# A change to a kernel

A Trainium2 kernel in raw Bass. Each change is traced through the code before it is run; then its result is given, and at the end why.

## The inputs

The reference program's inputs, by name, type and shape:

~~~text
x: float32 [16, 128, 1024]
ctx_4096: float32 [16, 128, 1024]
g_xattn: float32 [1]
g_ffn: float32 [1]
L0_xattn_weight: float32 [128, 128, 3]
L0_ffn_gate_w: float32 [1024, 8]
L0_ffn_up_w: float32 [1024, 2048]
L0_ffn_down_w: float32 [2048, 1024]
L0_ffn_fc1_w: float32 [1024, 512]
L0_ffn_fc2_w: float32 [512, 1024]
L0_ffn_expert_w: float32 [512, 512]
L0_ffn_ln_gamma: float32 [1024]
L0_ffn_ln_beta: float32 [1024]
~~~

## The kernel

This version passes the check below. Parts that the changes do not touch are left out, as marked.

~~~python
from contextlib import ExitStack
import concourse.bass as bass
from concourse import mybir
ALU = mybir.AluOpType
ACT = mybir.ActivationFunctionType
AX = mybir.AxisListType
F32 = mybir.dt.float32
F16 = mybir.dt.float16
BF16 = mybir.dt.bfloat16
I32 = mybir.dt.int32
P = 128
LN_EPS = 1e-5
COS_EPS = 1e-8
LOG_ACT = 10
LOG_W = 14
LAT_SHIFT = -15
HID_SHIFT = -45
WX, WG, WF1, WUP, W2E, WDN = range(6)
LO, HI = 0, 1
GROUP = 42
ORDER = [*(c for i in range(42) for c in (i, 43 + i, 86 + i)), 42, 85]
def flamingo_block(nc, x, ctx, g_xattn, g_ffn, w_xattn, w_gate, w_up, w_down, w_fc1, w_fc2,
                   w_expert, ln_gamma, ln_beta, out):
    B, C, T = x.shape
    IT = w_up.shape[1]
    LT = w_fc1.shape[1]
    NE = w_gate.shape[2]
    KB = T // P
    LAT = LT * P
    BB = 4
    NB = B // BB
    TOK = BB * C
    UT = LT + IT
    HALF = T // 2
    PAIR = TOK // 2
    G = 3
    NR = 4
    NSLOT = NR + G
    NT = T // P
    CTX = (NT + 1) * P
    D = B * T + 16
    S_IN = 16 * 2 * G
    T_ORDER = (2, 0, 1)
    with ExitStack() as es:
        def sb(name, shape, dt):
            return es.enter_context(nc.sbuf_tensor(name, shape, dt))
        def ps(name, shape):
            return es.enter_context(nc.psum_tensor(name, shape, F32))
        def sem(name):
            return es.enter_context(nc.semaphore(name))
        pair_dram = nc.dram_tensor("pair_scratch", (UT, P, 2 * KB * P), F16, kind="Internal").ap()
        sim_dram = nc.dram_tensor("sim_scratch", (G, D), F32, kind="Internal").ap()
        big = sb("big", [P, IT * T], F32)
        def up_raw(it):
            return big[:, it * T:(it + 1) * T].rearrange("p (k i) -> p k i", k=KB)
        dn = big[:, :].bitcast(F16).rearrange("p (c s h) -> p c s h", c=IT, s=2)
# ... lines 57 to 67 left out
        hid = sb("hid", [P, IT * TOK], F32)
# ... lines 69 to 83 left out
        ET = work[:, :, :].rearrange("p a (b l) -> p (a b) l", b=2)
# ... lines 85 to 95 left out
        scr = [scr_a[:, 0:T], scr_hid]
        f_b = [f_buf[:, :], hid[:, 5 * T:6 * T + 2]]
        U = [u_buf[:, :, :].bitcast(F16).rearrange("p g (s t) -> p g s t", s=2),
             lgb[:, 0:G * T].bitcast(F16).rearrange("p (g s t) -> p g s t", g=G, s=2)]
        U_first = [u_buf[:, :, :], lgb[:, 0:G * T].rearrange("p (g t) -> p g t", g=G)]
        S_first = [[sides_a[:, :], y[:, :], side_a[:, :]], [hid[:, (2 + k) * T:(3 + k) * T] for k in range(G)],
                   [big[:, (5 + k) * T:(6 + k) * T] for k in range(G)]]
        S_block = ([sides_a[:, :], y[:, :], scr[0]], [side_a[:, :], ring_f[:, 3, :], ring_f[:, 2, :]])
# ... lines 104 to 116 left out
        nmx = sb("nmx", [P, IT], F32)
        fro = sb("fro", [P, LT + IT], F32)
        amr = sb("amr", [P, 8], F32)
        wexp = sb("wexp", [P, 8], I32)
# ... lines 121 to 138 left out
        psR = ps("psR", [P, T])
        psP = ps("psP", [P, G, HALF])
        psM = ps("psM", [P, 512])
        up_bank = [psS[:, 0:512], psS[:, 512:1024], psR[:, 0:512], psR[:, 512:1024]]
        turn_bank = [psP[:, 2, :], psM[:, :]]
        norm_at = {WX: psP[:, 2, 8:10], WF1: psM[:, 500:501], WUP: psM[:, 0:IT], W2E: psM[:, 501:502],
                   WDN: psP[:, 2, 1:2]}
        def slot(t):
            s = t % NSLOT
            return ring[:, s] if s < NR else slot_u[:, s - NR]
        const_rdy = sem("const_rdy")
        small_in, g_in, gb_in = sem("small_in"), sem("g_in"), sem("gb_in")
        e_in, f2_in, f1_in = sem("e_in"), sem("f2_in"), sem("f1_in")
        upraw_in = [sem(f"upraw_in{k}") for k in range(IT // 2)]
        dnraw_in = [sem(f"dnraw_in{k}") for k in range(IT)]
        x_in = [sem(f"x_in{k}") for k in range(BB - 1)]
        x_first_in = [sem(f"x_first_in{k}") for k in range(BB)]
        ctx_in = sem("ctx_in")
        ctx_first_in = [sem(f"ctx_first_in{k}") for k in range(BB)]
        sim_in = [sem(f"sim_in{k}") for k in range(2)]
        sim_first = [sem(f"sim_first{k}") for k in range(BB)]
        simrow_out, edge_out = sem("simrow_out"), sem("edge_out")
        ring_in = [sem(f"ring_in{k}") for k in range(NR)]
        slot_out = [sem(f"slot_out{k}") for k in range(NSLOT)]
        out_done = sem("out_done")
        tanh_rdy = sem("tanh_rdy")
        amax_rdy, amax_all, scale_rdy = sem("amax_rdy"), sem("amax_all"), sem("scale_rdy")
        wx_hi, wx_rdy, gate_hi, gate_w_rdy = sem("wx_hi"), sem("wx_rdy"), sem("gate_hi"), sem("gate_w_rdy")
        w2_done, w2_out, w2_rdy, w2_sq = sem("w2_done"), sem("w2_out"), sem("w2_rdy"), sem("w2_sq")
        w2_hi, w2_lo = sem("w2_hi"), sem("w2_lo")
        fc1_hi, fc1_rdy = sem("fc1_hi"), sem("fc1_rdy")
        stg_hi, stg_rdy = sem("stg_hi"), sem("stg_rdy")
        dn_sq, dn_hi = sem("dn_sq"), sem("dn_hi")
        dn_rdy = [sem(f"dn_rdy{k}") for k in range(2)]
        prod1, prod0, prod_used = sem("prod1"), sem("prod0"), sem("prod_used")
# ... lines 174 to 179 left out
        p_done, comb = sem("p_done"), sem("comb")
        xn_rdy, tr_done, xt_hi, xt_rdy = sem("xn_rdy"), sem("tr_done"), sem("xt_hi"), sem("xt_rdy")
        xp_hi, xp_rdy, turn_begun, turned = sem("xp_hi"), sem("xp_rdy"), sem("turn_begun"), sem("turned")
        home_rdy = sem("home_rdy")
        up_done, up_evac = sem("up_done"), sem("up_evac")
        relu_rdy, sq_hid, h_hi, h_rdy = sem("relu_rdy"), sem("sq_hid"), sem("h_hi"), sem("h_rdy")
        l_hi = sem("l_hi")
        gate_done, rw_rdy = sem("gate_done"), sem("rw_rdy")
        s_done, r_done, s_evac, r_evac = sem("s_done"), sem("r_done"), sem("s_evac"), sem("r_evac")
        y_nrm, y_fin = sem("y_nrm"), sem("y_fin")
        r_half, nrm_half, fin_half = sem("r_half"), sem("nrm_half"), sem("fin_half")
        EARLY = NSLOT - NR
        W2_SPLIT = {5: (0, 1), 6: (1, 2), 9: (2, 3), 11: (3, 4)}
        DN_SQUARE = {t: (t - 2,) for t in range(2, IT)}
        DN_SQUARE[5] += (IT - 2,)
        DN_SQUARE[7] += (IT - 1,)
        SCALE_T = 16
        DN_SPLIT = {17: (0, 3), 18: (3, 6), 19: (6, 9)}
        DN_LATE = range(9, IT)
        DN_POOL = [5, 8, 11, 14]
        DN_DVE = [c for c in range(IT) if c not in DN_POOL]
        SIM_T = (3, 6, 9, 12)
        COS_T = 13
        X_T = 8
        XATTN_AT, XATTN_FIRST = (5, 0, 0, 0), (8, 12, 10, 6)
        def dn_lo_done(c):
            return (dn_rdy[1], DN_POOL.index(c) + 1) if c in DN_POOL else (dn_rdy[0], DN_DVE.index(c) + 1)
        def out_of(t):
            return slot_out[t % NSLOT], 16 * (t // NSLOT + 1)
        def sims_loads(m, j):
            if isinstance(m, int) and m == 0:
                return S_IN
            return S_IN * m if j == 0 else S_IN * (G * m - G + j)
        def x_loads(m, j):
            return 16 * (2 * m - 1 + j // (BB - 1)) if j % (BB - 1) == 0 else 16 * m
        def s_of(m, j):
            return S_first[j % 3] if isinstance(m, int) and m == 0 else S_block[min(j, 1)]
        def s_sem(m, j):
            return sim_first[j] if isinstance(m, int) and m == 0 else sim_in[min(j, 1)]
        def b_of(m, j):
            return j % 2 if isinstance(m, int) and m == 0 else 0
        def dn_raw(c):
            if c < IT - 2:
                return big[:, (c + 2) * T:(c + 3) * T]
            return lgb[:, LT * TOK + (c - IT + 2) * T:LT * TOK + (c - IT + 3) * T]
        block = es.enter_context(nc.Block())
        @block.sync
        def _(sp):
            def ahead(value):
                return value if isinstance(value, int) else sp.snap(sp.to_reg(value))
            def load_x(m, j):
                sp.dma_start(x_buf[j], x[bass.ds(BB * m + j, 1)].rearrange("o p t -> p (o t)"))\
                    .then_inc(x_in[j % (BB - 1)], 16)
            def store_out(n, j):
                sp.wait_ge(y_fin, ahead(BB * n + j + 1))
                sp.dma_start(out[bass.ds(BB * n + j, 1)].rearrange("o p t -> p (o t)"), y[:, :])\
                    .then_inc(out_done, 16)
            def load_ctx(m, j):
                q = BB * m + j
                if j > 0:
                    sp.wait_ge(prod_used, ahead(2 * q))
                sp.dma_start(scr_a[:, :], ctx[bass.ds(q, 1)].rearrange("o p t -> p (o t)"))\
                    .then_inc(ctx_in, 16)
            def store_sims(m):
                sp.wait_ge(simo_rdy, ahead(m + 1))
                for g, k in ((0, 0), (1, 1), (2, 0)):
                    row = sim_dram[g][bass.ds(BB * T * m + (1 if g == 0 else 0), BB * T)]
                    sp.dma_start(row.rearrange("(j p i) -> p j i", j=BB, p=P), simo[:, k])\
                        .then_inc(simrow_out, 16)
            def load_sims(m, j):
                rows = sim_dram[:, bass.ds((BB * m + j) * T, T)]
                for k, ends in enumerate((slice(0, 2), slice(0, 3, 2), slice(1, 3))):
                    sp.dma_start(s_of(m, j)[k][0:G * GROUP, :],
                                 rows.rearrange("(a g) t -> a g t", a=1).broadcast_to([GROUP, G, T]))\
                        .then_inc(s_sem(m, j), 16)
                    sp.dma_start(s_of(m, j)[k][G * GROUP:, :], rows[ends, :]).then_inc(s_sem(m, j), 16)
            def sims_used(m, j):
                q = BB * m + j
                by_vector, by_pool = ahead(2 * (q - BB) + 2), ahead(q - BB + 1)
                sp.wait_ge(f_lo_v, by_vector)
                sp.wait_ge(f_lo_p, by_pool)
            def turn(m, j):
                sp.wait_ge(xp_rdy, ahead(BB * (m - 1) + j + 1))
                sp.sem_inc(turn_begun, 1)
                sp.dma_start_transpose(xT[:, :, :, P * j:P * j + P].rearrange("p k s t -> p (k s) t"),
                                       x_pair.rearrange("p k s i -> p (k s i)")).then_inc(turned, 16)
            def load_tile(t):
                sp.dma_start(ring_f[:, t % NR, :].bitcast(F16), pair_dram[t]).then_inc(ring_in[t % NR], 16)
            def store_tile(t):
                sp.dma_start(pair_dram[t], slot(t).rearrange("p s k i -> p (s k i)"))\
                    .then_inc(slot_out[t % NSLOT], 16)
            def load_dn(c):
                sp.dma_start(dn_raw(c), w_down[P * c:P * c + P, :]).then_inc(dnraw_in[c], 16)
            def first_up_half():
                sp.wait_ge(p_done, 2 * BB)
                for c in (IT - 2, IT - 1):
                    load_dn(c)
                for it in range(IT):
                    sp.wait_ge(stg_rdy, it + 1)
                    store_tile(LT + it)
                    if it >= 2:
                        load_dn(it - 2)
                    if it == 2:
                        sp.wait_ge(tr_done, 2 * BB)
                        load_ctx(1, 0)
                        sp.wait_ge(w2_done, LT)
                        load_x(1, 0)
                    for j in range(1, BB):
                        if it == SIM_T[j]:
                            load_ctx(1, j)
                store_sims(1)
                first_sims(1)
                sp.wait_ge(w2_rdy, LT)
                load_x(1, 1)
            def first_sims(m):
                summed, stored, left = ahead(2 * BB * (m + 1)), ahead(48 * (m + 1)), ahead(16 * BB * (m - 1))
                sp.wait_ge(prod_used, summed)
                sp.wait_ge(simrow_out, stored)
                if not (isinstance(m, int) and m == 1):
                    sp.wait_ge(out_done, left)
                load_sims(m, 0)
            def up_half(n, phase_a):
                m = n + 1
                for t in range(NR, UT):
                    sp.wait_ge(up_done, ahead(UT * n + t - NR + 1))
                    load_tile(t)
                    if t == NR:
                        store_out(n - 1, BB - 1)
                        if phase_a:
                            load_ctx(m, 0)
                            sp.wait_ge(home_rdy, ahead(BB * n))
                            for j in range(2):
                                load_x(m, j)
                    if phase_a:
                        for j in range(1, BB):
                            if t == SIM_T[j] + 1:
                                load_ctx(m, j)
                        if t == COS_T + 3:
                            store_sims(m)
                            first_sims(m)
            def down_half(n, phase_a, first=False):
                m = n + 1
                for j in range(BB):
                    if not phase_a:
                        if j > 0:
                            store_out(n, j - 1)
                        continue
                    q = BB * m + j
                    if j == 0:
                        tiles, rows = ahead(UT * m), ahead(IT * m)
                        sp.wait_ge(up_done, tiles)
                        sp.wait_ge(h_rdy, rows)
                        if first:
                            for s in range(NR):
                                sp.wait_ge(slot_out[s], 16 * ((UT - 1 - s) // NSLOT + 1))
                        load_x(m, 2)
                        load_sims(m, 1)
                    else:
                        if j < BB - 1:
                            sims_used(m, j)
                            load_sims(m, j + 1)
                        store_out(n, j - 1)
                    if first and j == 0:
                        for k, done in enumerate((DN_DVE, DN_POOL)):
                            sp.wait_ge(dn_rdy[k], len(done))
                        sp.dma_start(gam, ln_gamma.rearrange("(a h) -> a h", a=1).broadcast_to([P, T]))\
                            .then_inc(gb_in, 16)
                        sp.dma_start(bet, ln_beta.rearrange("(a h) -> a h", a=1).broadcast_to([P, T]))\
                            .then_inc(gb_in, 16)
                    if j == 1:
                        sp.wait_ge(home_rdy, ahead(q - BB))
                        load_x(m, BB - 1)
                    if j == BB - 1:
                        load_tile(1)
                        sims_used(m, j)
                        for t in range(2, NR):
                            load_tile(t)
                        sp.wait_ge(home_rdy, ahead(q - BB))
                        load_tile(0)
                    turn(m, j)
            def load_up(k):
                sp.dma_start(big[:, 2 * k * T:(2 * k + 2) * T], w_up[:, 2 * k:2 * k + 2].rearrange("p a t -> p (a t)"))\
                    .then_inc(upraw_in[k], 16)
# ... lines 363 to 403 left out
        def _(pool):
            def products(m, j):
                q = BB * m + j
                pool.wait_ge(ctx_in, 16 * (q - BB + 1))
                pool.wait_ge(prod_used, 2 * q - 1)
                pool.tensor_tensor(sides_a[:, :], scr_a[:, 0:T], scr_a[:, P:CTX], ALU.mult)
                pool.drain().then_inc(prod1, 1)
                pool.tensor_tensor(scr_a[:, :], scr_a[:, :], scr_a[:, :], ALU.mult).then_inc(prod0, 1)
            def weigh(m, j):
                first = isinstance(m, int) and m == 0
                q = BB * m + j
                pool.wait_ge(f_rdy, q + 1)
                pool.wait_ge(s_sem(m, j), sims_loads(m, j))
                if first and j >= 2:
                    pool.wait_ge(p_done, 2 * (j - 1))
                if first:
                    for n, k in enumerate(T_ORDER[0:2]):
                        pool.tensor_tensor(U_first[j % 2][:, k, :], f_b[j % 2][:, k:k + T], s_of(m, j)[k],
                                           ALU.mult).then_inc(t_rdy, n + 1)
                    return
                for k in T_ORDER:
                    rows = s_of(m, j)[k]
                    pool.tensor_tensor(rows, f_b[b_of(m, j)][:, k:k + T], rows, ALU.mult).then_inc(t_rdy, 1)
            def f_lo(m, j):
                q, b, k = BB * m + j, b_of(m, j), T_ORDER[0]
                pool.wait_ge(f_hi, G * (q - BB) + 1)
                pool.tensor_tensor(U[b][:, k, 1, :], s_of(m, j)[k], U[b][:, k, 0, :], ALU.subtract)\
                    .then_inc(f_lo_p, 1)
            def finish(n, j):
                pool.wait_ge(y_nrm, BB * n + j + 1)
                pool.tensor_tensor(y[:, :], y[:, :], gam, ALU.mult)
                pool.drain()
                pool.tensor_tensor(y[:, :], y[:, :], home[:, j, :], ALU.add)
                pool.drain().then_inc(y_fin, 1)
            def keep(m, j):
                pool.wait_ge(xn_rdy, BB * m + j + 1)
                pool.tensor_tensor(home[:, j, :], x_buf[j], bet, ALU.add).then_inc(home_rdy, 1)
            def dn_lo(c):
                pool.wait_ge(dn_hi, c + 1)
                pool.tensor_scalar(dn_raw(c), dn_raw(c), wsc[:, WDN:WDN + 1], 1.0, ALU.mult, ALU.mult)
                pool.drain()
                pool.tensor_tensor(dn[:, c, LO, :], dn_raw(c), dn[:, c, HI, :], ALU.subtract)\
                    .then_inc(dn_rdy[1], 1)
            def move_w2(l0, l1):
                for l in range(l0, l1):
                    pool.wait_ge(w2_lo, l + 1)
                    pool.tensor_scalar(w2[:, l, HI, :], hi_tmp[:, l % 2, :], 1.0, 1.0, ALU.mult,
                                       ALU.mult).then_inc(w2_rdy, 1)
# ... lines 452 to 468 left out
            for j in range(BB):
                weigh(0, j)
            def up_half(n, phase_a, first=False):
                m = n + 1
                if not first:
                    finish(n - 1, BB - 1)
                    keep(n, BB - 1)
                if not phase_a:
                    return
                for j in range(BB):
                    products(m, j)
                    if first:
                        move_w2(*((0, 2), (2, 3), (3, 4), (4, 4))[j])
                weigh(m, 0)
                if first:
                    for c in DN_POOL[0:2]:
                        dn_lo(c)
            def down_half(n, phase_a, first=False):
                m = n + 1
                if not phase_a:
                    for j in range(BB - 1):
                        finish(n, j)
                    return
                f_lo(m, 0)
                for j in range(BB):
                    if first and j == 0:
                        for c in DN_POOL[2:]:
                            dn_lo(c)
                    if j < BB - 1:
                        weigh(m, j + 1)
                    if first and j == 0:
                        f_lo(m, 1)
                        pool.wait_ge(gb_in, 32)
                        pool.tensor_scalar(gam, gam, th[:, 1:2], 1.0, ALU.mult, ALU.mult)
                        pool.tensor_scalar(bet, bet, th[:, 1:2], 1.0, ALU.mult, ALU.mult)
                        pool.drain()
                        for k in range(BB):
                            pool.tensor_tensor(home[:, k, :], home[:, k, :], bet, ALU.add)
                        pool.drain()
                    if j > 0:
                        finish(n, j - 1)
                        keep(m, j - 1)
                    if j < BB - 1 and not (first and j == 0):
                        f_lo(m, j + 1)
# ... lines 513 to 520 left out
        def _(act):
            def std(k, q):
                act.wait_ge(var_rdy[k], q + 1)
                act.activation(sd[:, k, 1:2], sd[:, k, 0:1], ACT.Sqrt).then_inc(std_rdy[k], 1)
            def norms(m):
                act.wait_ge(s0_rdy, m + 1)
                act.activation(nrm[:, :, :], s0[:, :, :], ACT.Sqrt).then_inc(nrm_rdy, 1)
            def f_rows(m, j):
# ... lines 529 to 531 left out
                if first:
# ... lines 533 to 536 left out
                    act.activation(f, home[:, j, :], ACT.Identity, bias=rs_x[:, 1, j:j + 1],
                                   scale=rs_x[:, 0, j:j + 1]).then_inc(f_rdy, 1)
                else:
                    act.wait_ge(t_rdy, G * q)
                    act.activation(f, x_buf[j], ACT.Identity, bias=rs[:, LX, 1:2],
                                   scale=rs[:, LX, 0:1]).then_inc(f_rdy, 1)
            def f_his(m, j):
                q, b = BB * m + j, b_of(m, j)
                act.wait_ge(p_done, 2 * q)
                for n, k in enumerate(T_ORDER):
                    act.wait_ge(t_rdy, G * q + n + 1)
                    act.activation(U[b][:, k, 0, :], s_of(m, j)[k], ACT.Copy).then_inc(f_hi, 1)
            def x1_normal(m, j):
                first = isinstance(m, int) and m == 0
                act.wait_ge(rs_rdy[L1], BB * m + j + 1)
                act.activation(scr[j % 2 if first else 0], home[:, j, :] if first else x_buf[j],
                               ACT.Identity, bias=rs[:, L1, 1:2], scale=rs[:, L1, 0:1]).then_inc(xn_rdy, 1)
            def x_hi(m, j):
                act.drain()
                if not (isinstance(m, int) and BB * m + j == BB):
                    act.wait_ge(turned, 16 * (BB * (m - 1) + j))
                act.activation(x_pair[:, :, 0, :], scr[0].rearrange("p (k i) -> p k i", k=KB), ACT.Copy)\
                    .then_inc(xp_hi, 1)
            def first_xt_hi(j, h):
                act.wait_ge(tr_done, 2 * j + h + 1)
                act.activation(xT[:, 4 * h:4 * h + 4, 0, P * j:P * j + P],
                               turn_bank[h].rearrange("p (k t) -> p k t", k=4), ACT.Copy).then_inc(xt_hi, 1)
            def finish(n, j):
                q = BB * n + j
                std(LY, q)
                act.wait_ge(rs_rdy[LY], q + 1)
                act.activation(y[:, :], y[:, :], ACT.Identity, bias=rs[:, LY, 1:2],
                               scale=rs[:, LY, 0:1]).then_inc(y_nrm, 1)
            def take_s(n, j, phase_a):
                act.wait_ge(s_done, BB * n + j + 1)
                if not (isinstance(n, int) and BB * n + j == 0):
                    act.wait_ge(out_done, 16 * (BB * n + j))
                act.activation(y[:, :], psS[:, :], ACT.Copy, scale=c_s).then_inc(s_evac, 1)
            def up_half(n, phase_a, first=False):
                m = n + 1
                for t in range(UT):
                    act.wait_ge(up_done, UT * n + t + 1)
                    bank = up_bank[t % NR]
                    if t < LT:
                        act.activation(lat[:, t, 0, :], bank, ACT.Copy, scale=2.0 ** LAT_SHIFT)\
                            .then_inc(l_hi, 1)
                    else:
                        i = IT * n + t - LT
                        buf = hbuf[:, t % 2, :]
# ... lines 586 to 591 left out
                    if t >= LT:
                        act.wait_ge(sq_hid, i + 1)
                        act.activation(hT[:, t - LT, 0, :], hbuf[:, t % 2, :], ACT.Copy).then_inc(h_hi, 1)
                    if phase_a and t == X_T:
                        std(LX, BB * m)
                        f_rows(m, 0)
                    if phase_a and t == COS_T + first:
                        norms(m)
                    if first:
                        for l in range(*W2_SPLIT.get(t, (0, 0))):
                            w2_split_hi(l)
                        for c in DN_SQUARE.get(t, ()):
                            act.wait_ge(dnraw_in[c], 16)
                            act.activation(psP[:, 0:2, :], dn_raw(c).rearrange("p (h t) -> p h t", h=2), ACT.Square,
                                           accum_out=fro[:, LT + c:LT + c + 1])
                            act.drain().then_inc(dn_sq, 1)
                        for c in range(*DN_SPLIT.get(t, (0, 0))):
                            dn_split_hi(c)
                if first:
                    for s in range(NR, NSLOT):
                        act.wait_ge(slot_out[s], 16 * ((UT - 1 - s) // NSLOT + 1))
                if phase_a:
                    f_his(m, 0)
            def w2_split_hi(l):
                act.wait_ge(scale_rdy, 4)
                if l >= 2:
                    act.wait_ge(w2_rdy, l - 1)
                act.activation(hi_tmp[:, l % 2, :], w2_raw[:, l, :], ACT.Copy, scale=wsc[:, W2E:W2E + 1])\
                    .then_inc(w2_hi, 1)
            def dn_split_hi(c):
                act.wait_ge(scale_rdy, 5)
                if c >= 2:
                    act.wait_ge(*dn_lo_done(c - 2))
                act.activation(dn[:, c, HI, :], dn_raw(c), ACT.Copy, scale=wsc[:, WDN:WDN + 1])\
                    .then_inc(dn_hi, 1)
            def tile_hi(it):
                act.activation(slot(LT + it)[:, 0], up_raw(it), ACT.Copy, scale=wsc[:, WUP:WUP + 1])\
                    .then_inc(stg_hi, 1)
            def down_half(n, phase_a, first=False):
                m = n + 1
                for j in range(BB):
                    if first and j == 0:
                        for c in DN_LATE:
                            dn_split_hi(c)
                    if phase_a:
                        if j < BB - 1:
                            std(LX, BB * m + j + 1)
                            f_rows(m, j + 1)
                        std(L1, BB * m + j)
                        x1_normal(m, j)
                        x_hi(m, j)
                        if j < BB - 1:
                            f_his(m, j + 1)
                    take_s(n, j, phase_a)
                    if phase_a or j < BB - 1:
                        finish(n, j)
                if not phase_a:
                    std(LY, B - 1)
                    act.wait_ge(rs_rdy[LY], B)
                    for h in range(2):
                        yh = y[:, HALF * h:HALF * h + HALF]
                        act.activation(yh, yh, ACT.Identity, bias=rs[:, LY, 1:2], scale=rs[:, LY, 0:1])\
                            .then_inc(nrm_half, 1)
                    for h in range(2):
                        act.wait_ge(fin_half, h + 1)
                        act.dma_start(out[B - 1][:, HALF * h:HALF * h + HALF], y[:, HALF * h:HALF * h + HALF])\
                            .then_inc(out_done, 16)
            def up_square(it):
                act.wait_ge(upraw_in[it // 2], 16)
                act.drain()
                act.activation(squares, up_raw(it), ACT.Square, accum_out=nmx[:, it:it + 1])
            def w2_evac(l):
                act.wait_ge(w2_done, l + 1)
                if l == 2:
                    act.wait_ge(prod_used, 2 * BB)
                act.activation(w2_raw[:, l, :], (psS if l % 2 == 0 else psR)[:, :], ACT.Copy)\
                    .then_inc(w2_out, 1)
            def w2_squares(l):
                act.drain()
                act.activation(squares.rearrange("p k i -> p (k i)"), w2_raw[:, l, :], ACT.Square,
                               accum_out=fro[:, l:l + 1])
                act.drain().then_inc(w2_sq, 1)
            def ctx_squares(j):
                act.wait_ge(prod1, j + 1)
                act.activation(ctx_first[j], ctx_first[j], ACT.Square).then_inc(prod0, 1)
            act.dma_start(g_col[:, 0:1], g_xattn.rearrange("(a b) -> a b", a=1).broadcast_to([P, 1]))\
                .then_inc(g_in, 16)
# ... lines 679 to 747 left out
        def _(dve):
            def half_stats(k, src, h):
                dve.bn_stats(st[:, k, h, :], src[:, HALF * h:HALF * h + HALF])
            def stats(k, src, mvk, sdk, halves=(0, 1)):
                for h in halves:
                    half_stats(k, src, h)
                dve.drain()
                dve.bn_aggr(mvk, st[:, k, :, :].rearrange("p h s -> p (h s)"))
                dve.drain()
                dve.tensor_scalar(sdk[:, 0:1], mvk[:, 1:2], LN_EPS, None, ALU.add).then_inc(var_rdy[k], 1)
# ... lines 758 to 769 left out
            def normalise(k, q, src, scale, halves=(0, 1)):
                stats(k, src, mv[:, k, :], sd[:, k, :], halves)
                scale_bias(k, q, scale, mv[:, k, :], sd[:, k, :], rs[:, k, :])
            def sums(m, j):
                first = isinstance(m, int) and m == 0
                q = BB * m + j
                dve.wait_ge(prod1, q + 1)
                prods = prod_first[j % 2] if first else sides_a[:, :]
                dve.tensor_reduce(s1[:, j, :], prods.rearrange("p (i c) -> p i c", c=P), AX.X, ALU.add)\
                    .then_inc(prod_used, 1)
                dve.wait_ge(prod0, q + 1)
                rows = ctx_first[j] if first else scr_a[:, :]
                dve.tensor_reduce(s0[:, j, :], rows.rearrange("p (i c) -> p i c", c=P), AX.X, ALU.add)\
                    .then_inc(prod_used, 1)
            def cosines(m):
                dve.drain().then_inc(s0_rdy, 1)
                dve.wait_ge(nrm_rdy, m + 1)
                a, b, c = nrm[:, :, :], nt[:, 0], nt[:, 1]
                dve.tensor_scalar(a, a, COS_EPS, None, ALU.max)
                dve.drain()
                dve.reciprocal(b, a)
                dve.drain()
                dve.tensor_tensor(c, s0[:, :, :], b, ALU.mult)
                dve.drain()
                dve.tensor_tensor(a, a, c, ALU.add)
                dve.drain()
                dve.tensor_scalar(a, a, 0.5, COS_EPS, ALU.mult, ALU.max)
                dve.drain()
                dve.tensor_tensor(nt[:, 0, :, 0:NT], nrm[:, :, 0:NT], nrm[:, :, 1:NT + 1], ALU.mult)
                dve.tensor_tensor(nt[:, 1, :, 0:NT], nrm[:, :, 0:NT], nrm[:, :, 0:NT], ALU.mult)
                dve.drain()
                for k in range(2):
                    dve.reciprocal(nt[:, k, :, 0:NT], nt[:, k, :, 0:NT])
                dve.drain()
                if not (isinstance(m, int) and m == 0):
                    dve.wait_ge(simrow_out, 48 * m)
                dve.tensor_tensor(simo[:, 0], s1[:, :, :], nt[:, 0, :, 0:NT], ALU.mult)
                dve.tensor_tensor(simo[:, 1], s0[:, :, 0:NT], nt[:, 1, :, 0:NT], ALU.mult)
                dve.drain().then_inc(simo_rdy, 1)
            def fc1_los(t0, t1):
                for t in range(t0, t1):
                    dve.wait_ge(fc1_hi, t + 1)
                    dve.scalar_tensor_tensor(out=slot(t)[:, 1], in0=fc1_raw[:, t], scalar=wsc[:, WF1:WF1 + 1],
                                             in1=slot(t)[:, 0], op0=ALU.mult, op1=ALU.subtract)\
                        .then_inc(fc1_rdy, 1)
            def f_los(m, j):
                q, b = BB * m + j, b_of(m, j)
                for n, k in enumerate(T_ORDER[1:]):
                    dve.wait_ge(f_hi, G * (q - BB) + n + 2)
                    dve.tensor_tensor(U[b][:, k, 1, :], s_of(m, j)[k], U[b][:, k, 0, :], ALU.subtract)\
                        .then_inc(f_lo_v, 1)
            def weigh_last(j):
                dve.wait_ge(f_rdy, j + 1)
                dve.wait_ge(s_sem(0, j), sims_loads(0, j))
                if j >= 2:
                    dve.wait_ge(p_done, 2 * (j - 1))
                k = T_ORDER[2]
                dve.tensor_tensor(U_first[j % 2][:, k, :], f_b[j % 2][:, k:k + T], s_of(0, j)[k],
                                  ALU.mult).then_inc(t_first, 1)
            def combine(m, j):
                first = isinstance(m, int) and m == 0
                q = BB * m + j
                xr = home[:, j, :] if first else x_buf[j]
                for h in range(2):
                    xh = xr[:, HALF * h:HALF * h + HALF]
                    dve.wait_ge(p_done, 2 * q + h + 1)
                    dve.scalar_tensor_tensor(out=xh, in0=psP[:, h, :], scalar=c_first if first else c_x, in1=xh,
                                             op0=ALU.mult, op1=ALU.add).then_inc(comb, 1)
                dve.drain()
                normalise(L1, q, xr, 2.0 ** LOG_ACT)
            def x_stats(m, j):
                dve.wait_ge(x_in[j % (BB - 1)], x_loads(m, j))
                normalise(LX, BB * m + j, x_buf[j], 2.0 ** LOG_ACT)
# ... lines 843 to 869 left out
            def x_lo(m, j):
                dve.wait_ge(xp_hi, BB * (m - 1) + j + 1)
                dve.tensor_tensor(x_pair[:, :, 1, :], scr[0].rearrange("p (k i) -> p k i", k=KB),
                                  x_pair[:, :, 0, :], ALU.subtract).then_inc(xp_rdy, 1)
            def first_xt_lo(j, h):
                dve.wait_ge(xt_hi, 2 * j + h + 1)
                dst = xT[:, 4 * h:4 * h + 4, :, P * j:P * j + P]
                dve.tensor_tensor(dst[:, :, 1, :], turn_bank[h].rearrange("p (k t) -> p k t", k=4),
                                  dst[:, :, 0, :], ALU.subtract).then_inc(xt_rdy, 1)
            def pow2(lo, hi, src, mult, add):
                dve.tensor_scalar(src, src, 2.0 ** -80, None, ALU.max)
                dve.drain()
                dve.tensor_scalar(wexp[:, lo:hi], src.bitcast(I32), mult, add, ALU.mult, ALU.add)
                dve.drain()
                dve.tensor_scalar(wsc[:, lo:hi].bitcast(I32), wexp[:, lo:hi], -2.0 ** 23,
                                  (254 + LOG_W) * 2.0 ** 23, ALU.mult, ALU.add)
                dve.tensor_scalar(wp[:, lo:hi].bitcast(I32), wexp[:, lo:hi], 2.0 ** 23, None, ALU.mult)
                dve.drain()
            def take_r(n, j):
                q = BB * n + j
                dve.wait_ge(r_done, q + 1)
                dve.wait_ge(s_evac, q + 1)
                dve.scalar_tensor_tensor(out=y[:, :], in0=psR[:, :], scalar=rw[:, j:j + 1], in1=y[:, :],
                                         op0=ALU.mult, op1=ALU.add).then_inc(r_evac, 1)
            def y_stats(n, j):
                dve.drain()
                normalise(LY, BB * n + j, y, 1.0)
# ... lines 897 to 910 left out
            def w2_split_lo(l):
                dve.wait_ge(w2_hi, l + 1)
                dve.scalar_tensor_tensor(out=w2[:, l, LO, :], in0=w2_raw[:, l, :], scalar=wsc[:, W2E:W2E + 1],
                                         in1=hi_tmp[:, l % 2, :], op0=ALU.mult, op1=ALU.subtract)\
                    .then_inc(w2_lo, 1)
            def dn_lo(c):
                dve.wait_ge(dn_hi, c + 1)
                dve.scalar_tensor_tensor(out=dn[:, c, LO, :], in0=dn_raw(c), scalar=wsc[:, WDN:WDN + 1],
                                         in1=dn[:, c, HI, :], op0=ALU.mult, op1=ALU.subtract)\
                    .then_inc(dn_rdy[0], 1)
            def tile_lo(it):
                dve.wait_ge(stg_hi, it + 1)
                dve.scalar_tensor_tensor(out=slot(LT + it)[:, 1], in0=up_raw(it), scalar=wsc[:, WUP:WUP + 1],
                                         in1=slot(LT + it)[:, 0], op0=ALU.mult, op1=ALU.subtract)\
                    .then_inc(stg_rdy, 1)
            def norm_sum(k, c0, c1):
                dve.tensor_reduce(amx[:, k:k + 1], fro[:, c0:c1], AX.X, ALU.add)
                dve.drain().then_inc(amax_rdy, 1)
            def norm_scale(k, turn):
                dve.wait_ge(amax_all, turn)
                dve.tensor_copy(amr[:, k:k + 1], norm_at[k])
                dve.drain()
                pow2(k, k + 1, amr[:, k:k + 1], 2.0 ** -24, 63.5)
            def up_half(n, phase_a, first=False):
                m = n + 1
                for t in range(UT):
                    bank = up_bank[t % NR]
                    if t < LT:
                        dve.wait_ge(l_hi, LT * n + t + 1)
                        dve.scalar_tensor_tensor(out=lat[:, t, 1, :], in0=bank, scalar=2.0 ** LAT_SHIFT,
                                                 in1=lat[:, t, 0, :], op0=ALU.mult, op1=ALU.subtract)\
                            .then_inc(up_evac, 1)
                    else:
                        i = IT * n + t - LT
                        dve.wait_ge(relu_rdy, i + 1)
# ... lines 946 to 948 left out
                        dve.drain().then_inc(sq_hid, 1)
                    for j in range(BB if phase_a else 0):
                        if t == SIM_T[j] + first:
                            sums(m, j)
                    if first and EARLY + t < IT:
                        tile_lo(EARLY + t)
                    if t >= LT:
                        dve.wait_ge(h_hi, i + 1)
                        dve.tensor_tensor(hT[:, t - LT, 1, :], hbuf[:, t % 2, :], hT[:, t - LT, 0, :],
                                          ALU.subtract).then_inc(h_rdy, 1)
                    if phase_a and t == X_T:
                        x_stats(m, 0)
                    if phase_a and t == COS_T + first:
                        cosines(m)
                    if first and t == SCALE_T - 1:
                        dve.wait_ge(dn_sq, IT)
                        norm_sum(WDN, LT, LT + IT)
                    if first and t == SCALE_T:
                        norm_scale(WDN, 5)
                        dve.tensor_scalar(coef[:, 4:5], wp[:, WUP:WUP + 1], wp[:, WUP:WUP + 1],
                                          wp[:, WDN:WDN + 1], ALU.mult, ALU.mult)
                        dve.drain()
                        dve.tensor_scalar(c_s, coef[:, 4:5], 2.0 ** -17, None, ALU.mult)
                        dve.drain().then_inc(scale_rdy, 1)
                    if first:
                        for l in range(*W2_SPLIT.get(t, (0, 0))):
                            w2_split_lo(l)
                        for c in range(*DN_SPLIT.get(t, (0, 0))):
                            if c in DN_DVE:
                                dn_lo(c)
                routing(n)
                if phase_a:
                    f_los(m, 0)
            def down_half(n, phase_a, first=False):
                m = n + 1
                for j in range(BB):
                    if first and j == 0:
                        for c in DN_LATE:
                            if c in DN_DVE:
                                dn_lo(c)
                    if phase_a:
                        if j < BB - 1:
                            x_stats(m, j + 1)
                        combine(m, j)
                        x_lo(m, j)
                        if j < BB - 1:
                            f_los(m, j + 1)
                    if not phase_a and j == BB - 1:
                        last_rows()
                        continue
                    take_r(n, j)
                    y_stats(n, j)
# ... lines 1001 to 1036 left out
            dve.scalar_tensor_tensor(out=wx[:, :, 1, :], in0=wx_raw.rearrange("p (g o) -> p g o", g=G),
                                     scalar=wsc[:, WX:WX + 1], in1=wx[:, :, 0, :], op0=ALU.mult,
                                     op1=ALU.subtract).then_inc(wx_rdy, 1)
            dve.wait_ge(gate_hi, 1)
            dve.scalar_tensor_tensor(out=gate[:, :, NE:2 * NE], in0=gate_raw, scalar=wsc[:, WG:WG + 1],
                                     in1=gate[:, :, 0:NE], op0=ALU.mult, op1=ALU.subtract)\
                .then_inc(gate_w_rdy, 1)
            weigh_last(0)
            weigh_last(1)
# ... lines 1046 to 1085 left out
        def _(pe):
            def norm_over_rows(k, n, turn):
                pe.wait_ge(amax_rdy, turn)
                sums = nmx[:, :] if k == WUP else amx[:, k:k + n]
                pe.matmul(norm_at[k], ones_f[:, :], sums, start=True, stop=True,
                          skip_group_check=True).then_inc(amax_all, 1)
            def xattn(m, j):
                q, b = BB * m + j, b_of(m, j)
                pe.wait_ge(f_lo_v, 2 * (q - BB) + 2)
                pe.wait_ge(f_lo_p, q - BB + 1)
                pe.wait_ge(comb, 2 * q)
                for h in range(2):
                    for k in range(G):
                        for n, (w, v) in enumerate(((0, 0), (0, 1), (1, 0))):
                            mm = pe.matmul(psP[:, h, :], wx[:, k, w, :], U[b][:, k, v, HALF * h:HALF * h + HALF],
                                           start=(k == 0 and n == 0), stop=(k == G - 1 and n == 2))
                    mm.then_inc(p_done, 1)
            def xattn_first(j):
                pe.wait_ge(t_rdy, G * (j + 1))
                pe.wait_ge(t_first, j + 1)
                if j == 0:
                    pe.wait_ge(small_in, 32)
                else:
                    pe.wait_ge(comb, 2 * j)
                for h in range(2):
                    for n, k in enumerate(T_ORDER):
                        mm = pe.matmul(psP[:, h, :], wx_raw[:, P * k:P * k + P],
                                       U_first[j % 2][:, k, HALF * h:HALF * h + HALF], start=(n == 0), stop=(n == G - 1))
                    mm.then_inc(p_done, 1)
            def turn_first(j, h):
                if h == 0:
                    pe.wait_ge(xn_rdy, j + 1)
                if j > 0:
                    pe.wait_ge(xt_rdy, 2 * (j - 1) + h + 1)
                else:
                    pe.wait_ge(scale_rdy, h + 1)
                for k in range(4):
                    mm = pe.transpose(turn_bank[h][:, P * k:P * k + P],
                                      scr[j % 2][:, P * (4 * h + k):P * (4 * h + k) + P], ident[:, :])
                mm.then_inc(tr_done, 1)
            def tile(rows, t, cols):
                for k in range(KB):
                    for a, b in ((0, 0), (0, 1), (1, 0)):
                        mm = pe.matmul(up_bank[t % NR][:, cols], rows[:, a, k, :], xT[:, k, b, cols],
                                       start=(k == 0 and a == 0 and b == 0), stop=(k == KB - 1 and a == 1),
                                       skip_group_check=True)
                return mm
            def first_up_half():
                pe.wait_ge(xt_rdy, 2 * BB)
                for t in range(LT):
                    tile(slot(t), t, slice(PAIR, TOK)).then_inc(up_done, 1)
                    if t == 0:
                        norm_over_rows(WUP, IT, 3)
                norm_over_rows(W2E, 1, 4)
                for t in range(LT, UT):
                    pe.wait_ge(stg_rdy, t - LT + 1)
                    pe.wait_ge(up_evac, t - NR + 1)
                    tile(slot(t), t, slice(0, TOK)).then_inc(up_done, 1)
                    if t == SCALE_T:
                        norm_over_rows(WDN, 1, 5)
                gates(0)
            def up_half(n):
                pe.wait_ge(turned, 16 * BB * n)
                for t in range(UT):
                    pe.wait_ge(ring_in[t % NR], 16 * ((n - 1) * (UT // NR) + t // NR + 1))
                    if t >= NR:
                        pe.wait_ge(up_evac, UT * n + t - NR + 1)
                    else:
                        pe.wait_ge(s_evac if t < 2 else r_evac, BB * n)
                    tile(ring[:, t % NR], t, slice(0, TOK)).then_inc(up_done, 1)
                gates(n)
            def gates(n):
                if not (isinstance(n, int) and n == 0):
                    pe.wait_ge(rw_rdy, n)
                for j in range(BB):
                    c0 = 128 + 2 * NE * j
                    for k in range(KB):
                        pe.matmul(psM[:, c0:c0 + 2 * NE], xT[:, k, 0, P * j:P * j + P], gate[:, k, :],
                                  start=(k == 0), stop=False, skip_group_check=True)
                        mm = pe.matmul(psM[:, c0:c0 + NE], xT[:, k, 1, P * j:P * j + P], gate[:, k, 0:NE],
                                       start=False, stop=(k == KB - 1), skip_group_check=True)
                mm.then_inc(gate_done, 1)
# ... lines 1168 to 1179 left out
            def routed(j, l0, l1, halves=(0, 1)):
                for l in range(l0, l1):
                    for a, b in ((0, HI), (0, LO), (1, HI)):
                        for h in halves:
                            mm = pe.matmul(psR[:, HALF * h:HALF * h + HALF], lat[:, l, a, P * j:P * j + P],
                                           w2[:, l, b, HALF * h:HALF * h + HALF],
                                           start=(l == 0 and a == 0 and b == HI),
                                           stop=(l == LT - 1 and a == 1))
                return mm
            def down_half(n, phase_a, first=False):
                m = n + 1
                for j in range(BB):
                    q = BB * n + j
                    if j == 0:
                        pe.wait_ge(up_evac, UT * (n + 1) - 2)
                        pe.wait_ge(h_rdy, IT * (n + 1) - 2)
                        if first:
                            pe.wait_ge(w2_rdy, LT)
                    else:
                        pe.wait_ge(s_evac, q)
                    done = 0
                    if phase_a:
                        done = (XATTN_FIRST if first else XATTN_AT)[j]
                        shared(j, 0, done, first and j == 0)
                        xattn(m, j)
                    if j == 0:
                        shared(j, done, IT - 2, first)
                        done = IT - 2
                        pe.wait_ge(h_rdy, IT * (n + 1))
                    shared(j, done, IT, first and j == 0).then_inc(s_done, 1)
                    if j > 0:
                        pe.wait_ge(r_evac, q)
                    else:
                        pe.wait_ge(up_evac, UT * (n + 1))
                    if not phase_a and j == BB - 1:
                        for h in range(2):
                            routed(j, 0, LT, (h,)).then_inc(r_half, 1)
                        continue
                    routed(j, 0, LT).then_inc(r_done, 1)
# ... lines 1219 to 1256 left out
            turn_first(3, 1)
            pe.wait_ge(wx_rdy, 1)
            pe.wait_ge(gate_w_rdy, 1)
            first_up_half()
            down_half(0, True, first=True)
# ... lines 1262 to 1266 left out
def by_tile(w):
    rows, cols = w.shape
    return w.reshape(rows // P, P, cols // P, P).transpose(1, 2, 0, 3).reshape(P, cols // P, rows)
def kernel(**inputs):
# ... lines 1271 to 1275 left out
    B, C, T = x.shape
# ... lines 1277 to 1295 left out
    for name in laid:
        a = np.ascontiguousarray(laid[name])
        arrays[f"in_{name}"] = a
        args.append(nc.dram_tensor(f"in_{name}", a.shape, mybir.dt.from_np(a.dtype), kind="ExternalInput").ap())
    out = nc.dram_tensor("out_rows", tuple(x.shape), F32, kind="ExternalOutput").ap()
# ... lines 1301 to 1304 left out
~~~

## The check

Each version is built for the chip and then run in the instruction-level simulator with its race detector on. The run must end, and the outputs must be finite and agree with the reference within bounds. A version can fail by a data race, a semaphore race, a deadlock, NaN or inf, wrong values, a read of memory that it has not written, or a refusal by the build. The simulator fills memory that was never written with NaN and refuses most reads of bytes that still belong to an earlier tile.

## Change 1, to the kernel above

~~~diff
--- before.py
+++ after.py
@@ -151,6 +151,7 @@
         e_in, f2_in, f1_in = sem("e_in"), sem("f2_in"), sem("f1_in")
         upraw_in = [sem(f"upraw_in{k}") for k in range(IT // 2)]
         dnraw_in = [sem(f"dnraw_in{k}") for k in range(IT)]
+        dnsq_in = [sem(f"dnsq_in{k}") for k in range(IT - 2)]
         x_in = [sem(f"x_in{k}") for k in range(BB - 1)]
         x_first_in = [sem(f"x_first_in{k}") for k in range(BB)]
         ctx_in = sem("ctx_in")
@@ -189,14 +190,15 @@
         y_nrm, y_fin = sem("y_nrm"), sem("y_fin")
         r_half, nrm_half, fin_half = sem("r_half"), sem("nrm_half"), sem("fin_half")
         EARLY = NSLOT - NR
-        W2_SPLIT = {5: (0, 1), 6: (1, 2), 9: (2, 3), 11: (3, 4)}
-        DN_SQUARE = {t: (t - 2,) for t in range(2, IT)}
-        DN_SQUARE[5] += (IT - 2,)
-        DN_SQUARE[7] += (IT - 1,)
-        SCALE_T = 16
-        DN_SPLIT = {17: (0, 3), 18: (3, 6), 19: (6, 9)}
-        DN_LATE = range(9, IT)
-        DN_POOL = [5, 8, 11, 14]
+        W2_SPLIT = {8: (0, 1), 9: (1, 2), 12: (2, 3), 13: (3, 4)}
+        DN_SQUARE = {1: (0,), 2: (1,), 3: (2,), 4: (3, 14), 5: (4, 15), 6: (5, 6), 7: (7, 8), 8: (9,), 9: (10,),
+                     10: (11,), 11: (12, 13)}
+        SQUARED = [c for t in sorted(DN_SQUARE) for c in DN_SQUARE[t]]
+        DN_ROW = [2, 3, 4, 5, 6, 7, 2, 3, 4, 5, 6, 7, 4, 5]
+        SUM_T, SCALE_T = 11, 14
+        DN_SPLIT = {15: (0, 3), 16: (3, 6), 17: (6, 9), 18: (9, 12), 19: (12, 15)}
+        DN_LATE = range(15, IT)
+        DN_POOL = [1, 4, 7, 10, 13]
         DN_DVE = [c for c in range(IT) if c not in DN_POOL]
         SIM_T = (3, 6, 9, 12)
         COS_T = 13
@@ -218,6 +220,8 @@
             return sim_first[j] if isinstance(m, int) and m == 0 else sim_in[min(j, 1)]
         def b_of(m, j):
             return j % 2 if isinstance(m, int) and m == 0 else 0
+        def dn_first(c):
+            return hid[:, DN_ROW[c] * T:(DN_ROW[c] + 1) * T] if c < IT - 2 else dn_raw(c)
         def dn_raw(c):
             if c < IT - 2:
                 return big[:, (c + 2) * T:(c + 3) * T]
@@ -270,17 +274,28 @@
                     .then_inc(slot_out[t % NSLOT], 16)
             def load_dn(c):
                 sp.dma_start(dn_raw(c), w_down[P * c:P * c + P, :]).then_inc(dnraw_in[c], 16)
+            def load_dn_first(c):
+                if c >= 6:
+                    used = DN_ROW.index(DN_ROW[c]) if c < 12 else c - 4
+                    sp.wait_ge(dn_sq, SQUARED.index(used) + 1)
+                sp.dma_start(dn_first(c), w_down[P * c:P * c + P, :]).then_inc(dnsq_in[c], 16)
             def first_up_half():
                 sp.wait_ge(p_done, 2 * BB)
                 for c in (IT - 2, IT - 1):
                     load_dn(c)
+                sp.wait_ge(tr_done, 2 * BB)
+                sp.wait_ge(wx_rdy, 1)
+                sp.wait_ge(gate_w_rdy, 1)
+                for c in range(6):
+                    load_dn_first(c)
                 for it in range(IT):
                     sp.wait_ge(stg_rdy, it + 1)
                     store_tile(LT + it)
+                    if 5 <= it < 13:
+                        load_dn_first(it + 1)
                     if it >= 2:
                         load_dn(it - 2)
                     if it == 2:
-                        sp.wait_ge(tr_done, 2 * BB)
                         load_ctx(1, 0)
                         sp.wait_ge(w2_done, LT)
                         load_x(1, 0)
@@ -314,9 +329,10 @@
                         for j in range(1, BB):
                             if t == SIM_T[j] + 1:
                                 load_ctx(m, j)
-                        if t == COS_T + 3:
+                        if t == COS_T + 5:
                             store_sims(m)
-                            first_sims(m)
+                if phase_a:
+                    first_sims(m)
             def down_half(n, phase_a, first=False):
                 m = n + 1
                 for j in range(BB):
@@ -478,10 +494,13 @@
                 for j in range(BB):
                     products(m, j)
                     if first:
-                        move_w2(*((0, 2), (2, 3), (3, 4), (4, 4))[j])
+                        move_w2(*((0, 0), (0, 0), (0, 2), (2, 4))[j])
+                if first:
+                    for c in DN_POOL[0:3]:
+                        dn_lo(c)
                 weigh(m, 0)
                 if first:
-                    for c in DN_POOL[0:2]:
+                    for c in DN_POOL[3:]:
                         dn_lo(c)
             def down_half(n, phase_a, first=False):
                 m = n + 1
@@ -491,9 +510,6 @@
                     return
                 f_lo(m, 0)
                 for j in range(BB):
-                    if first and j == 0:
-                        for c in DN_POOL[2:]:
-                            dn_lo(c)
                     if j < BB - 1:
                         weigh(m, j + 1)
                     if first and j == 0:
@@ -601,9 +617,9 @@
                         for l in range(*W2_SPLIT.get(t, (0, 0))):
                             w2_split_hi(l)
                         for c in DN_SQUARE.get(t, ()):
-                            act.wait_ge(dnraw_in[c], 16)
-                            act.activation(psP[:, 0:2, :], dn_raw(c).rearrange("p (h t) -> p h t", h=2), ACT.Square,
-                                           accum_out=fro[:, LT + c:LT + c + 1])
+                            act.wait_ge(dnsq_in[c] if c < IT - 2 else dnraw_in[c], 16)
+                            act.activation(psP[:, 0:2, :], dn_first(c).rearrange("p (h t) -> p h t", h=2),
+                                           ACT.Square, accum_out=fro[:, LT + c:LT + c + 1])
                             act.drain().then_inc(dn_sq, 1)
                         for c in range(*DN_SPLIT.get(t, (0, 0))):
                             dn_split_hi(c)
@@ -620,6 +636,7 @@
                     .then_inc(w2_hi, 1)
             def dn_split_hi(c):
                 act.wait_ge(scale_rdy, 5)
+                act.wait_ge(dnraw_in[c], 16)
                 if c >= 2:
                     act.wait_ge(*dn_lo_done(c - 2))
                 act.activation(dn[:, c, HI, :], dn_raw(c), ACT.Copy, scale=wsc[:, WDN:WDN + 1])\
@@ -960,7 +977,7 @@
                         x_stats(m, 0)
                     if phase_a and t == COS_T + first:
                         cosines(m)
-                    if first and t == SCALE_T - 1:
+                    if first and t == SUM_T:
                         dve.wait_ge(dn_sq, IT)
                         norm_sum(WDN, LT, LT + IT)
                     if first and t == SCALE_T:
~~~

### Trace

1. Hunks in order.
- New `dnsq_in`, 14 semaphores.
- Tables: `W2_SPLIT` moves to t=8, 9, 12, 13. `DN_SQUARE` is regrouped over t=1..11. `SQUARED`, `DN_ROW` and `SUM_T=11` are new, and `SCALE_T=14`. `DN_SPLIT` covers c=0..14, `DN_LATE` is 15 only, `DN_POOL=[1,4,7,10,13]`.
- `dn_first(c)`: rows 2..7 of `hid`, or `dn_raw(c)` for 14 and 15.
- SP: `load_dn_first`; three waits ahead of the stores; `tr_done` leaves `it == 2`.
- SP `up_half`: `store_sims` at t=18, `first_sims` after the loop.
- Pool: `move_w2` is later; all of its `dn_lo` calls sit in `up_half`.
- ACT: squares read `dn_first`; `dn_split_hi` gains a wait on `dnraw_in[c]`.
- DVE: `norm_sum(WDN)` at t=11.

2. Sizes. `DN_SQUARE` with 14 and 15 gives IT=16; LT=4, UT=20, TOK=512, T=1024 (KB=8), NSLOT=7, EARLY=3. `hid` is 16*512 = 8192 words, eight rows of T. `DN_ROW` reaches row 7, ending at 8192, in bounds. The printed semaphore lists plus 14 stay below the 256 on the core that the Trainium skill's overview gives, of which some are reserved.

3. Is every column squared once? `SQUARED` is 0,1,2,3,14,4,15,5,6,7,8,9,10,11,12,13: sixteen entries, each c once. `fro[:, LT + c]` is therefore full and `dn_sq` reaches 16. No column is left unwritten for `norm_sum`.

4. Reuse of a staging row. c=6 uses row 2, `used`=0, waits `dn_sq` 1. c=11 uses row 7, `used`=5, waits 8. c=12 uses row 4: its last occupant is c=8, `used = c - 4` = 8, waits 11. c=13 uses row 5, `used`=9, waits 12. `act.drain().then_inc(dn_sq, 1)` follows each square, so the read has ended before the DMA overwrites it.

5. Does `hT` land on a staged row too early? Its declaration is left out; if it covers `hid`, column i takes words 512i onward, so row r is i=2r and 2r+1, written at t=i+4. Row 2 is first written at t=8, last squared at t=6 (c=6). Row 3: t=10 against 7. Row 4: t=12 against 11 (c=12). Row 5: t=14 against 11. Row 6: t=16 against 9. Row 7: t=18 against 10. ACT issues both, with a drain between; DVE's low half waits for `h_hi`. The tightest case is one trip apart and holds.

6. Are old occupants of `hid` gone when c=0..5 load? `S_first[1]` in rows 2..4 and `f_b[1]` in row 5 feed `U_first`, whose matmuls end before `p_done` 8. Transposes reading `scr_hid` end by `tr_done` 8. Projection and gate weights may sit there too; `wx_rdy` and `gate_w_rdy` come after the ACT high and DVE low reads. Other aliases are in left-out lines and cannot be checked.

7. Can those waits block a producer? `wx_rdy` and `gate_w_rdy` precede `weigh_last(0)` on DVE. `tr_done` comes from the first phase, whose PE part runs before `first_up_half`. The printed part shows no need for an up-tile store there: the three early tiles use slots 4, 5, 6. Nothing printed closes a cycle.

8. SP against the squares. At it=5, `stg_rdy` 6 comes from DVE t=2 and c=6 needs the square of ACT t=1. At it=7, c=8 needs t=3. At it=10, c=11 needs `dn_sq` 8, inside t=6. At it=11, c=12 needs `dn_sq` 11, t=7, which needs c=8 loaded at it=7. At it=12, c=13 needs `dn_sq` 12, t=8, which needs c=9 loaded at it=8.
The other direction: ACT t=11 needs c=12 and c=13, so `stg_rdy` 13 from DVE t=9. `load_ctx(1,2)` at it=9 waits for `prod_used` 12, given at DVE t=7. At it=12, `load_dn_first(13)` stands before `load_ctx(1,3)`, which waits for DVE t=10. No cycle.

9. Scale chain. DVE t=11 waits for `dn_sq` 16, ACT's t=11 work. PE adds the norm after tile 14, which needs `up_evac` 11, and `amax_rdy` 5 from DVE t=11. DVE t=14 finishes `cosines(1)` with ACT's `norms(1)`, also t=14, then takes `amax_all` 5 and raises `scale_rdy`. ACT first needs 5 at t=15. The norm goes to `psP[:, 2, 1:2]`; the squares write banks 0 and 1 of `psP`. No bank is shared.

10. Second-matrix moves. `w2_split_hi(2)` at t=12 waits for `w2_rdy` 1. Pool reaches `move_w2(0,2)` after `products(1,2)`, which needs the context loaded at it=9 and `prod_used` 11, both from DVE t=7. `w2_lo` 2 is from DVE t=9. `products(1,3)` feeds sums at DVE t=13 and comes before `move_w2(2,4)`, which waits for `w2_lo` 4 from the end of DVE t=13. The split of l=3 needs `w2_rdy` 2, already given. This proceeds. `hi_tmp` and `w2_raw` have left-out declarations; `load_x(1, 1)` still waits for `w2_rdy` LT, whereas `load_sims(1, 0)` does not. An alias with `y` would be exposed by the later move, but no printed line shows one.

11. In-place split. `dn[:, c]` fills big row c; `dn_raw(c)` is row c+2. ACT c=2 waits for low 0 on DVE t=15. c=3 waits for Pool's 1, c=5 for 3 on DVE t=16, c=9 for Pool's 7, c=12 for Pool's 10. Pool does 10 after `weigh(1, 0)`, which needs `f_rdy` (ACT t=8) and the loads issued after `simo_rdy` 2 (DVE t=14), neither needing ACT t=19. c=14 waits for 12 on DVE t=19; c=15 waits for 13, whose high half precedes it at t=19. `DN_LATE` on DVE does c=15. Counts are 5 and 11, as `dn_lo_done` and the `gb_in` gate calculate.

12. Moving the square off `dn_raw` takes away its old arrival wait. The added `act.wait_ge(dnraw_in[c], 16)` restores it before the high read; low reads follow `dn_hi`. Each load into row c+2 still follows `stg_rdy` c+3, so `up_raw(c + 2)` has been read. By t=15 rows 0 and 1 are also spent.

13. ACT's first square at t=1 overwrites `psP` banks 0 and 1. `up_done` 2 comes after PE's `xt_rdy` 8, which follows every DVE `combine` of block 0. Ordered.

14. Steady `up_half`: `store_sims` at t=18 needs `simo_rdy` from DVE t=13, and `first_sims` keeps its three waits. PE's tiles need ring loads, issued sooner now, and `f_his` comes after all tiles. The delay cannot starve PE.

15. Weighing: the riskiest new access is the DMA into `hid` row 4 for c=12 and its square one trip before that row may be overwritten. The `dn_sq` 11 wait and ACT order with its drain close it. The residual doubt is in the unseen aliases of `hid` and `hi_tmp`. Every printed chain closes, so the forecast is a pass.

Verdict before the run: it passes the check (chance of passing: 77 in 100).

### Result

The version passed the check. It also gave the right result on a Trainium2 chip.

## Why change 1 passed

A near version deadlocked:

~~~text
DeadlockException: Deadlock detected!
simulate(): machine quiescent with 11 timeline(s) still parked — deadlock:
  Core 0: ACT waits for PL, PL waits for ACT.
  The program has branches, so an instruction said to be still to come may never run.
  Core 0: ACT is stuck at I-1428 (Activation, kernel.py:642): dn_rdy1 (Sem198) is 3 and must be >= 4. PL I-798 (TensorTensor, kernel.py:461) would add 1, but comes 3 instructions after I-794, where PL is stuck; 1 more instruction would add to it.
[cut]
~~~

From that version to this one:

~~~diff
--- before.py
+++ after.py
@@ -500,4 +500,7 @@
                         dn_lo(c)
                 weigh(m, 0)
+                if first:
+                    for c in DN_POOL[3:]:
+                        dn_lo(c)
             def down_half(n, phase_a, first=False):
                 m = n + 1
@@ -508,7 +511,4 @@
                 f_lo(m, 0)
                 for j in range(BB):
-                    if first and j == 0:
-                        for c in DN_POOL[3:]:
-                            dn_lo(c)
                     if j < BB - 1:
                         weigh(m, j + 1)
~~~

The tightest spot is the ring between ACT and Pool at the end of the first up half. `DN_SPLIT` now reaches c=14 at t=19, and `act.wait_ge(*dn_lo_done(c - 2))` makes c=12 wait for Pool's low part of c=10, the fourth entry of `DN_POOL`. ACT gives `f_hi` only afterwards, in `f_his(m, 0)`.

This version runs `for c in DN_POOL[3:]` after `weigh(m, 0)`, before Pool's `f_lo(m, 0)`. That `weigh` needs `f_rdy` from t=8 and sim loads that follow DVE's t=14, so nothing in it needs ACT's t=19.

The near version left the loop behind `f_lo(m, 0)`, whose wait is `pool.wait_ge(f_hi, G * (q - BB) + 1)`, at least 1. Its message fits: `dn_rdy1` is 3 (c=1, 4, 7) and must be 4; PL I-798 would add one, 3 instructions after I-794. The printed part of the message does not name Pool's wait, but the repair moves the loop across `f_lo(m, 0)` and nothing else, so that wait is the one that closed the ring. The "1 more instruction" is c=13.

The kernel before the change could keep `DN_POOL[2:]` after `f_lo`, because its up half split only c up to 8, and c=8 needs just low 6.

The rule, from code and message: a producer must not sit behind a wait that its consumer satisfies later. This version also gave the right result on the chip.

The trace in hindsight. Step 11 decided it: it put Pool's 10 after `weigh(1, 0)`, "neither needing ACT t=19", which is what the near version broke. It did not name `f_lo` and `f_hi` as the closing half of the ring.

Step 6 is false in one detail: "`f_b[1]` in row 5". The slice `hid[:, 5 * T:6 * T + 2]` also takes two words of row 6, which is staged too; the same `p_done` wait of 8 covers them.

Steps 5, 6, 7, 10 and 13 rested partly on left-out lines: the declaration of `hT`, other aliases of `hid`, the first phase, `hi_tmp` and `w2_raw`. The pass settles for the simulator that no alias there races, and the chip gave the right result.

To carry over. When split work is moved earlier on one engine, find for each wait on another engine's low part where that engine issues it, and check that no earlier wait there needs a later instruction of the first engine.
